# A change to a kernel

A Trainium2 kernel in raw Bass. Each change is traced through the code before it is run; then its result is given, and at the end why.

## The inputs

The reference program's inputs, by name, type and shape:

~~~text
dense_ctx: float32 [2048, 16]
ids: int32 [2048, 24]
tbl_0: float32 [125000, 16]
tbl_1: float32 [125000, 16]
tbl_2: float32 [125000, 16]
tbl_3: float32 [1250, 16]
tbl_4: float32 [12500, 16]
tbl_5: float32 [1250, 16]
tbl_6: float32 [12500, 16]
tbl_7: float32 [125000, 16]
tbl_8: float32 [125000, 16]
tbl_9: float32 [1000, 16]
tbl_10: float32 [125000, 16]
tbl_11: float32 [1250, 16]
tbl_12: float32 [12500, 16]
tbl_13: float32 [125000, 16]
tbl_14: float32 [125000, 16]
tbl_15: float32 [125000, 16]
tbl_16: float32 [125000, 16]
tbl_17: float32 [12500, 16]
tbl_18: float32 [12500, 16]
tbl_19: float32 [1000, 16]
tbl_20: float32 [125000, 16]
tbl_21: float32 [12500, 16]
tbl_22: float32 [125000, 16]
tbl_23: float32 [1000, 16]
W_top1: float32 [208, 512]
b_top1: float32 [512]
W_top2: float32 [512, 256]
b_top2: float32 [256]
W_top3: float32 [256, 1]
L0_rec_W0: float32 [576, 64]
L0_rec_W1: float32 [1536, 64]
L0_rec_W2: float32 [1536, 64]
~~~

## The kernel

This version passes the check below. Parts that the changes do not touch are left out, as marked.

~~~python
from contextlib import ExitStack
import concourse.bass as bass
from concourse import mybir
F32 = mybir.dt.float32
F32R = mybir.dt.float32r
I32 = mybir.dt.int32
U32 = mybir.dt.uint32
ALU = mybir.AluOpType
ACT = mybir.ActivationFunctionType
AX = mybir.AxisListType
B, F, D, H, DENSE = 2048, 24, 16, 64, 16
T1, T2 = 512, 256
TB = 128
TILES = B // TB
SLOTS = 2 * TILES
SB = TB // 2
COLS = SB * D
BLK = COLS // 2
BB = BLK // D
CH = COLS // 128
CB = 64 // D
G = BLK // 128
GC = BLK // 64
SH = 15
SHC = 5
ONE = SHC * F
KX = 3 * F
FC = F // 2
GF = F + 1
HG, FG = 16, 8
HGS, FGS = H // HG, F // FG
STEPS = HGS * FGS
NZ = 6
MOST = F - 3
GP = 4
PAIRED = 8
GROUPS = SLOTS // GP
NB = B // 512
HALF = 256
TURNED = 2 * F
PICKS = [2 * ONE, F, 128]
def tower(nc, x):
    with ExitStack() as ctx:
        def sb(name, shape, dt=F32):
            return ctx.enter_context(nc.sbuf_tensor(name, shape, dt))
        def sem(name):
            return ctx.enter_context(nc.semaphore(name))
# ... lines 48 to 57 left out
        w1 = sb("w1", [128, STEPS, H])
        w2 = sb("w2", [128, F, H])
        wt1a = sb("wt1a", [2 * H, T1])
        wt1b = sb("wt1b", [H + DENSE, T1])
        wt2 = sb("wt2", [128, T1 // 128, T2])
        wt3 = sb("wt3", [128, T2 // 128])
        bt1 = sb("bt1", [128, T1 // 128])
        bt2 = sb("bt2", [128, T2 // 128])
        ident = sb("ident", [128, 128])
        field = sb("field", [128, 2 * F])
        pair_sums = sb("pair_sums", [128, 3, ONE], F32R)
        wide = sb("wide", [128, FGS, 128], F32R)
        own_row = sb("own_row", [128, CB])
        idx = sb("idx", [128, TILES, F], I32)
        emb = sb("emb", [TB, 2, F, D])
        parts = sb("parts", [TB, D, 64], F32R)
        rows_of = sb("rows_of", [128, HGS, 128])
        emb_t = sb("emb_t", [TB, 2, D, F])
        x0p = sb("x0p", [128, 2, 2, BLK], F32R)
        squares = sb("squares", [128, 3, COLS])
        x1 = sb("x1", [128, 2, BLK])
        x1w = sb("x1w", [128, 2, HGS, COLS])
# ... lines 80 to 91 left out
        ring = [ctx.enter_context(nc.psum_tensor(f"ring{i}", [128, 2, BLK], F32)) for i in range(2)]
        acc = [ctx.enter_context(nc.psum_tensor(f"acc{i}", [128, BLK], F32)) for i in range(2)]
        pair = ctx.enter_context(nc.psum_tensor("misc", [128, 2, BLK], F32))
        misc = [pair[:, i, :] for i in range(2)]
        ident_in, w0_in, weights_in = sem("ident_in"), sem("w0_in"), sem("weights_in")
        ids_in = [sem(f"ids_in{i}") for i in range(2)]
        gathered, gathered_most = [sem(f"gathered{i}") for i in range(2)], sem("gathered_most")
        field_step, picks_done = sem("field_step"), sem("picks_done")
        pads_zeroed = sem("pads_zeroed")
        w0_added, pairs_turned, pairs_copied, mix_done = sem("w0_added"), sem("pairs_turned"), sem("pairs_copied"), sem("mix_done")
        w0_mixed, w0_copied, ones_done = sem("w0_mixed"), sem("w0_copied"), sem("ones_done")
        fold_done, third_copied = sem("fold_done"), sem("third_copied")
        hi_done, lo_done = sem("hi_done"), sem("lo_done")
        turned, turn_copied = sem("turned"), sem("turn_copied")
        half_turned = sem("half_turned")
        hi_half, lo_half, turn_half = sem("hi_half"), sem("lo_half"), sem("turn_half")
        first_copied, turn_helped = sem("first_copied"), sem("turn_helped")
        x1_spread, x1w_spread = sem("x1_spread"), sem("x1w_spread")
        sums_ready, squared = sem("sums_ready"), sem("squared")
        x1_ready, x1_copied, x1_summed = sem("x1_ready"), sem("x1_copied"), sem("x1_summed")
        x1w_in = [[sem(f"x1w_in{i}{h}") for h in range(HGS)] for i in range(2)]
        x0w_ready, multiplied, contracted = sem("x0w_ready"), sem("multiplied"), sem("contracted")
        x2_copied, x2t_ready, x2t_copied = sem("x2_copied"), sem("x2t_ready"), sem("x2t_copied")
        emb_t_done = sem("emb_t_done")
        emb_t_stored = [sem(f"emb_t_stored{i}") for i in range(2)]
# ... lines 117 to 121 left out
        mm2_ready, h2_done = sem("mm2_ready"), sem("h2_done")
        mm3_ready, y_done = sem("mm3_ready"), sem("y_done")
        stored = sem("stored")
        LAST = SLOTS - 1
        x0_rows = bass.AP(x["x0_rows"].tensor, 0, [[D * F, B], [1, D * F]])
        def x1_bank(p):
            return acc[0 if p == 2 else (p + 1) % 2]
        def squares_of(p, c):
            if p < PAIRED:
                return 3 * p + c + 1
            return 3 * PAIRED + 5 * ((p - PAIRED) // 2) + 3 * (p % 2) + c + 1
        def thirds_of(p):
            return (p - PAIRED) // 2 + 1
        def stores_of(t):
            return 16 * (t // 2 + 1)
        def diags_of(q):
            return 16 * CB * (q // 2 + 1)
        def gathers_of(t):
            return 16 * F * (t // 2 + 1) - (0 if t % 2 else 16 * MOST)
        def products_of(n):
            return HGS * (n + 1)
        def loads_of(q):
            return 32 * (q // 2 + q % 2)
        def tile_turned_in(q):
            if q in (2, 4):
                return q // 2 + 1
            return (q + 3) // 2 if q % 2 == 1 and q >= 5 and (q + 3) // 2 < TILES else None
        def sums_of(q):
            return None if q == 0 or q + 2 >= SLOTS else "late" if q in (2, 4) else "plain"
        block = ctx.enter_context(nc.Block())
        @block.sync
        def _(sp):
            sp.dma_start(idx[:, 0, :], x["ids"][0:TB, :]).then_inc(ids_in[0], 16)
            sp.dma_start(ident[:, :], x["picks"][:, -128:]).then_inc(ident_in, 16)
            sp.dma_start(idx[:, 1:, :], x["ids"][TB:, :].rearrange("(t p) f -> p t f", p=TB)).then_inc(ids_in[1], 16)
            sp.dma_start(w0a[:, :, :], x["w0_upper"].rearrange("(c p) o -> p c o", p=ONE)).then_inc(w0_in, 16)
            sp.dma_start(w0b[:, :, :], x["w0_lower"].rearrange("(c p) o -> p c o", p=ONE)).then_inc(w0_in, 16)
            sp.dma_start(unlike[:, :], x["unlike"]).then_inc(w0_in, 16)
            sp.dma_start(w1[:, :, :], x["w1"].rearrange("(c p) o -> p c o", p=128)).then_inc(weights_in, 16)
            for k in range(2):
                rows = x["w2"].rearrange("(f h) o -> h f o", h=H)
# ... lines 163 to 180 left out
            def store_emb_t(t):
                sp.wait_ge(emb_t_done, t + 1)
                sp.dma_start(x0_rows[t * TB:(t + 1) * TB, :], emb_t[:, t % 2, :, :].rearrange("p d f -> p (d f)"))\
                  .then_inc(emb_t_stored[t % 2], 16)
# ... lines 185 to 209 left out
        def _(pool):
            def gather(t):
                pool.wait_ge(ids_in[min(t, 1)], 16)
                if t >= 2:
                    pool.wait_ge(lo_done, t - 1)
                    pool.wait_ge(emb_t_done, t - 1)
                for f in range(F):
                    nc.gpsimd.indirect_dma_start(
                        out=emb[:, t % 2, f, :], out_offset=None, in_=x["tables"][f],
                        in_offset=bass.IndirectOffsetOnAxis(ap=idx[:, t, f:f + 1].bitcast(U32), axis=0),
                    ).then_inc(gathered_most if t == 0 and f < MOST else gathered[t % 2], 16)
            for t in range(TILES):
                gather(t)
        @block.scalar
        def _(act):
            copy = ACT.Copy
            def split_hi(t):
                act.wait_ge(gathered[t % 2], gathers_of(t))
                act.wait_ge(turned, t)
                nc.scalar.activation(parts[:, :, 0:F], emb[:, t % 2].rearrange("p f d -> p d f"), copy).then_inc(hi_done, 1)
            def copy_turned(t):
                act.wait_ge(turned, t + 1)
                for r in range(4):
                    for odd in range(2):
                        rows = pair[64 * odd:64 * odd + TURNED].rearrange("p k (j r g b) -> p r g (k j) b", r=4, g=GC, b=CB)
                        cols = x0p[64 * (r % 2):64 * (r % 2) + TURNED, t % 2, r // 2, :]
                        last = nc.scalar.activation(cols.rearrange("p (g j e b) -> p e g j b", g=GC, e=2, b=CB)[:, odd],
                                                    rows[:, r], copy)
                    if r == 1:
                        last.then_inc(half_turned, 1)
                last.then_inc(turn_copied, 1)
            def square(p, c, b):
                act.wait_ge(sums_ready, squares_of(p, c))
                if c == 0 and p > 0:
                    act.wait_ge(x1_ready, p)
                height = 128 if c == 2 and p >= PAIRED else ONE
                sums = (pair if b is None else ring[b])[0:height]
                nc.scalar.activation(squares[0:height, c, :], sums.rearrange("p k c -> p (k c)"), ACT.Square)\
                    .then_inc(squared, 1)
            def copy_x1(p):
                act.wait_ge(x1_ready, p + 1)
                if p == 2:
                    act.wait_ge(x1_spread, HGS)
                if p >= 3:
                    for h in range(HGS):
                        act.wait_ge(x1w_in[p % 2][h], loads_of(p - 2))
                if p >= 2:
                    act.wait_ge(x1_summed, p - 1)
                nc.scalar.activation(x1[:, p % 2, :], x1_bank(p)[:, :], copy).then_inc(x1_copied, 1)
            def copy_third(p, b):
                act.wait_ge(x1_ready, p + 1)
                if p > PAIRED:
                    act.wait_ge(x1_copied, p)
                nc.scalar.activation(third[:, :], ring[b][:, 0, :], copy).then_inc(third_copied, 1)
            def copy_x1w(h, out):
                act.wait_ge(x1_spread, h + 1)
                nc.scalar.activation(x1w[:, 0, h, :], out.rearrange("p k c -> p (k c)"), copy).then_inc(x1w_spread, 1)
            def copy_x2(q):
                act.wait_ge(contracted, STEPS * (q + 1))
                if q >= 1:
                    act.wait_ge(x2t_ready, q)
                nc.scalar.activation(x2[:, :], acc[q % 2][:, :], copy).then_inc(x2_copied, 1)
            def copy_x2t(q):
                act.wait_ge(x2t_ready, q + 1)
                if q >= 1:
                    act.wait_ge(gram_ready, q)
                nc.scalar.activation(x2t[:, :, :, :].rearrange("p g k o -> p (g k o)"), misc[1][:, :], copy).then_inc(x2t_copied, 1)
            def turn_emb(t):
                act.wait_ge(gathered[t % 2], gathers_of(t))
                if t >= 2:
                    act.wait_ge(emb_t_stored[t % 2], stores_of(t - 2))
                nc.scalar.activation(emb_t[:, t % 2, :, :], emb[:, t % 2].rearrange("p f d -> p d f"), copy).then_inc(emb_t_done, 1)
# ... lines 282 to 290 left out
            def copy_z2(g):
                rows = z12[:, g * GP * SB:(g + 1) * GP * SB].rearrange("p (s k b) -> p k s b", k=2, b=BB)
                act.wait_ge(gram_copied, 2 * GP * (g + 1))
                for k in range(2):
                    last = nc.scalar.activation(rows[0:H, k], gram[H * k:H * k + H, 0, :].rearrange("p (s b) -> p s b", b=BB), copy)
                last.then_inc(z2_copied, 1)
# ... lines 297 to 319 left out
            def hidden2(nb, b):
                for m in range(2):
                    act.wait_ge(mm2_ready, 2 * nb + m + 1)
                    if m == 0 and nb >= 1:
                        act.wait_ge(mm3_ready, nb)
                    nc.scalar.activation(h2[:, m, :], ring[b][:, m, :], ACT.Relu, bias=bt2[:, m:m + 1]).then_inc(h2_done, 1)
            def copy_y(nb, b):
                act.wait_ge(mm3_ready, nb + 1)
                for k in range(2):
                    nc.scalar.activation(y[H * k:H * k + 1, nb, :], ring[b][H * k:H * k + 1, 0, 0:256], copy).then_inc(y_done, 1)
# ... lines 330 to 390 left out
            def hidden1_half(last, m):
                cols = slice(last * HALF, (last + 1) * HALF)
                act.wait_ge(mm1_ready, 4 * (NB - 1 + last) + m + 1)
                if m == 0 and last == 0:
                    act.wait_ge(mm2_ready, 2 * (NB - 1))
                nc.scalar.activation(h1[:, m, cols], ring[m // 2][:, m % 2, 0:HALF], ACT.Relu, bias=bt1[:, m:m + 1]).then_inc(h1_done, 1)
            def hidden2_half(last, m):
                cols = slice(last * HALF, (last + 1) * HALF)
                act.wait_ge(mm2_ready, 2 * (NB - 1 + last) + m + 1)
                if m == 0 and last == 0:
                    act.wait_ge(mm3_ready, NB - 1)
                nc.scalar.activation(h2[:, m, cols], ring[0][:, m, 0:HALF], ACT.Relu, bias=bt2[:, m:m + 1]).then_inc(h2_done, 1)
            def copy_y_half(last):
                act.wait_ge(mm3_ready, NB + last)
                nc.scalar.activation(y[H * last:H * last + 1, NB - 1, :], acc[0][H * last:H * last + 1, 0:HALF], copy).then_inc(y_done, 1)
            act.wait_ge(pairs_turned, 1)
            act.wait_ge(pads_zeroed, 5)
            for c in range(3):
                last = nc.scalar.activation(mix[:, c, ::SHC], ring[0][0:ONE, 0, c * F:(c + 1) * F], copy, scale=-0.5)
            last.then_inc(pairs_copied, 1)
            act.wait_ge(w0_added, 3)
            nc.scalar.activation(w0[:, 1:3, :], w0a[:, 1:3, :], copy, scale=0.5)
            act.wait_ge(w0_mixed, 1)
            nc.scalar.activation(w0[:, 0, :], ring[0][0:ONE, 1, 0:H], copy)
            nc.scalar.activation(w0_pair[:, :], ring[1][:, 0, 0:H], copy, scale=0.5).then_inc(w0_copied, 1)
            act.wait_ge(gathered_most, 16 * MOST)
            act.wait_ge(gathered[0], gathers_of(0))
            for half in range(2):
                cols = slice(half * D // 2, (half + 1) * D // 2)
                nc.scalar.activation(parts[:, cols, 0:F], emb[:, 0].rearrange("p f d -> p d f")[:, cols], copy)\
                    .then_inc(hi_done if half else hi_half, 1)
            act.wait_ge(turn_half, 1)
            for r in range(4):
                for odd in range(2):
                    rows = misc[0][64 * odd:64 * odd + TURNED].rearrange("p (j r g b) -> p r g j b", r=4, g=GC, b=CB)[:, r]
                    cols = x0p[64 * (r % 2):64 * (r % 2) + TURNED, 0, r // 2, :]
                    last = nc.scalar.activation(cols.rearrange("p (g k j e b) -> p k e g j b", g=GC, k=2, e=2, b=CB)[:, 0, odd], rows, copy)
                if r == 1:
                    last.then_inc(first_copied, 1)
            last.then_inc(turn_copied, 1)
            square(0, 0, 0)
            square(0, 1, 1)
            square(0, 2, 0)
            copy_x1(0)
            for h in range(HGS):
                copy_x1w(h, ring[1] if h % 2 else pair)
            for c in range(3):
                square(1, c, None)
            copy_x1(1)
# ... lines 440 to 477 left out
        def _(dve):
            def split_lo(t):
                dve.wait_ge(hi_done, t + 1)
                nc.vector.tensor_tensor(parts[:, :, F:2 * F], emb[:, t % 2].rearrange("p f d -> p d f"),
                                        parts[:, :, 0:F].bitcast(F32), ALU.subtract).then_inc(lo_done, 1)
# ... lines 483 to 494 left out
            def add_third(p):
                dve.wait_ge(third_copied, thirds_of(p))
                dve.wait_ge(x1_ready, p + 1)
                for h in range(HGS):
                    dve.wait_ge(x1w_in[p % 2][h], loads_of(p - 2))
                dve.wait_ge(x1_summed, p - 1)
                nc.vector.tensor_tensor(x1[:, p % 2, :], x1_bank(p)[:, :], third[:, :], ALU.add).then_inc(x1_copied, 1)
            def sum_x1(p):
                dve.wait_ge(x1_copied, p + 1)
                nc.vector.tensor_reduce(sum1[:, p * BB:(p + 1) * BB], x1[:, p % 2, :].rearrange("p (g d b) -> p g b d", d=D, b=CB),
                                        AX.X, ALU.add).then_inc(x1_summed, 1)
            def add_odd(g):
                dve.wait_ge(z2_copied, g + 1)
                dve.wait_ge(out2_copied, 2 * g + 2)
                rows = z12[H:2 * H, g * GP * SB:(g + 1) * GP * SB].rearrange("p (s k b) -> p s k b", k=2, b=BB)
                sums = odd_sums[H:2 * H, :, :].rearrange("p k (s b) -> p s k b", b=BB)
                nc.vector.tensor_tensor(rows, rows, sums, ALU.add).then_inc(z12_done, 1)
            def slot(q):
                t = tile_turned_in(q)
                for s in range(STEPS):
                    product(q, s)
                    if s == 3 and q > GP and q % GP == 1:
                        add_odd(q // GP - 1)
                    if s == 3 and t is not None and t > 4:
                        split_lo(t)
                    if s == 5 and t is not None and t <= 4:
                        split_lo(t)
                    if s == 0 and q == 1:
                        split_lo(1)
                    if s == 7 and q < 2:
                        sum_x1(q)
                    if s == 11 and q == 1:
                        sum_x1(2)
                    if s == 7 and 2 <= q < LAST:
                        sum_x1(q + 1)
                if q % 2 == 1 and PAIRED <= q + 2 < SLOTS:
                    add_third(q + 2)
            nc.vector.memset(parts[:, :, 2 * F:64].bitcast(F32), 0.0).then_inc(pads_zeroed, 1)
            nc.vector.memset(mix[:, :, :], 0.0).then_inc(pads_zeroed, 1)
            nc.vector.memset(diag[:, :, :, :, :], 0.0).then_inc(pads_zeroed, 1)
            for k in range(2):
                nc.vector.memset(x0p[64 * k + 32:64 * k + 64].bitcast(F32), 0.0).then_inc(pads_zeroed, 1)
            dve.wait_ge(ident_in, 16)
            nc.vector.tensor_tensor(field[:, 0:F], ident[:, 0:F], ident[:, F:2 * F], ALU.add).then_inc(field_step, 1)
            nc.vector.tensor_tensor(field[:, F:2 * F], ident[:, 64:64 + F], ident[:, 64 + F:64 + 2 * F], ALU.add).then_inc(field_step, 1)
            dve.wait_ge(field_step, 2)
            nc.vector.tensor_tensor(field[:, 0:F], field[:, 0:F], field[:, F:2 * F], ALU.add).then_inc(field_step, 1)
            dve.wait_ge(field_step, 3)
            nc.vector.tensor_copy(field[:, F:2 * F], field[:, 0:F]).then_inc(field_step, 1)
            dve.wait_ge(field_step, 4)
            dve.wait_ge(pads_zeroed, 3)
            for c in range(3):
                picked = pair_sums[:, c, :].rearrange("p (f k) -> p k f", k=SHC)
                for k in range(SHC):
                    if c == 0 and k == 0:
                        nc.vector.tensor_copy(picked[:, k, :], field[:, 0:F])
                    else:
                        first = SHC * c + k
                        nc.vector.tensor_tensor(picked[:, k, :], field[:, 0:F], field[:, first:first + F], ALU.add)
            nc.vector.memset(third_sums[:, :, :].bitcast(F32), 0.0).then_inc(pads_zeroed, 1)
            dve.wait_ge(pads_zeroed, 6)
            for j in range(2):
                for k in range(2):
                    first = 64 * j + F * k
                    nc.vector.tensor_tensor(third_sums[:, j, first:first + F], field[:, 0:F],
                                            field[:, 2 * SHC + k:2 * SHC + k + F], ALU.add)
                first = 64 * j + 2 * F
                nc.vector.tensor_tensor(third_sums[:, j, first:first + FC], field[:, 0:FC], field[:, FC:F], ALU.add)
            shifted = ident[0:ONE, 0:ONE].rearrange("p (f k) -> p k f", k=SHC)
            nc.vector.memset(fold[:, :], 0.0).then_inc(pads_zeroed, 1)
            dve.wait_ge(pads_zeroed, 7)
            for j in range(2):
                for k in range(2):
                    first, shift = 64 * j + F * k, 2 * SHC + k
                    nc.vector.tensor_tensor(fold[:, first:first + F - shift], shifted[:, k, 0:F - shift], shifted[:, 4 - k, shift:F], ALU.add)
                    nc.vector.tensor_tensor(fold[:, first + F - shift:first + F], shifted[:, k, F - shift:F], shifted[:, 4 - k, 0:shift], ALU.add)
                first = 64 * j + 2 * F
                nc.vector.tensor_tensor(fold[:, first:first + FC], shifted[:, 2, 0:FC], shifted[:, 2, FC:F], ALU.add).then_inc(fold_done, 1)
            for f in range(FGS):
                nc.vector.tensor_copy(wide[:, f, :].rearrange("p (h f) -> p h f", f=FG),
                                      field[:, f * FG:(f + 1) * FG].unsqueeze(1).broadcast_to([128, HG, FG])).then_inc(picks_done, 1)
            for k in range(2):
                for h in range(HGS):
# ... lines 578 to 581 left out
            nc.vector.tensor_reduce(own_row[:, :], ident[:, :].rearrange("p (d b) -> p b d", b=CB), AX.X, ALU.add)\
                .then_inc(ones_done, 1)
            dve.wait_ge(w0_in, 48)
            nc.vector.scalar_tensor_tensor(w0a[:, 0, :], w0b[:, 0, :], unlike[:, 0:1], w0a[:, 0, :], ALU.mult, ALU.add)\
                .then_inc(w0_added, 1)
            nc.vector.tensor_tensor(w0a[:, 1, :], w0a[:, 1, :], w0b[:, 1, :], ALU.add).then_inc(w0_added, 1)
            nc.vector.tensor_scalar(own_part[:, :], unlike[:, :], -1.0, 1.5, ALU.mult, ALU.add).then_inc(w0_added, 1)
            dve.wait_ge(w0_added, 3)
            dve.wait_ge(pairs_copied, 1)
            nc.vector.scalar_tensor_tensor(mix[:, 0, :], ident[0:ONE, 0:ONE], own_part[:, 0:1], mix[:, 0, :], ALU.mult, ALU.add)\
                .then_inc(mix_done, 1)
            dve.wait_ge(ones_done, 1)
            for s in range(2):
                nc.vector.tensor_copy(diag[:, s, :, :, 0], own_row[:, :].unsqueeze(1).broadcast_to([128, CH, CB]))\
                    .then_inc(ones_done, 1)
            for half in range(2):
                cols = slice(half * D // 2, (half + 1) * D // 2)
                dve.wait_ge(hi_done if half else hi_half, 1)
                nc.vector.tensor_tensor(parts[:, cols, F:2 * F], emb[:, 0].rearrange("p f d -> p d f")[:, cols],
                                        parts[:, cols, 0:F].bitcast(F32), ALU.subtract).then_inc(lo_done if half else lo_half, 1)
            dve.wait_ge(turned, 1)
            for r in range(4):
                for odd in range(2):
                    rows = misc[1][64 * odd:64 * odd + TURNED].rearrange("p (j r g b) -> p r g j b", r=4, g=GC, b=CB)[:, r]
                    cols = x0p[64 * (r % 2):64 * (r % 2) + TURNED, 0, r // 2, :]
                    last = nc.vector.tensor_copy(cols.rearrange("p (g k j e b) -> p k e g j b", g=GC, k=2, e=2, b=CB)[:, 1, odd], rows)
                if r % 2 == 1:
                    last.then_inc(turn_helped, 1)
            for q in range(SLOTS):
                slot(q)
            add_odd(GROUPS - 1)
        @block.tensor
        def _(pe):
            def turn(t):
                if t == 0:
                    pe.wait_ge(lo_half, 1)
                else:
                    pe.wait_ge(lo_done, t + 1)
                flat = pair.rearrange("p k c -> p (k c)")
                order = ident.rearrange("p (c b r) -> p c r b", r=2, b=CB)
                for j in range(D // 2):
                    if t == 0 and j == D // 4:
                        m.then_inc(turn_half, 1)
                        pe.wait_ge(lo_done, 1)
                    m = nc.tensor.transpose(flat[:, j * 128:(j + 1) * 128].rearrange("p (c r b) -> p c r b", r=2, b=CB),
                                            parts[:, 2 * j:2 * j + 2, :].rearrange("b e p -> b (e p)").bitcast(F32), order)
                m.then_inc(turned, 1)
            def spread_x0(n):
                q, f = n // FGS, n % FGS
                for k in range(2):
                    rows = slice(64 * k, 64 * k + TURNED)
                    m = nc.tensor.matmul(ring[n % 2][:, k, :], wide[rows, f, :], x0p[rows, q // 2 % 2, q % 2, :], start=True, stop=True)
                m.then_inc(x0w_ready, 1)
            def spread_x1(h, out):
                for k in range(2):
                    m = nc.tensor.matmul(out[:, k, :], rows_of[64 * k:64 * k + 64, h, :], x1[64 * k:64 * k + 64, 0, :], start=True, stop=True)
                m.then_inc(x1_spread, 1)
            def add_pairs(p, c, b):
                sums = pair if b is None else ring[b]
                for k in range(2):
                    rows = slice(64 * k, 64 * k + TURNED)
                    m = nc.tensor.matmul(sums[0:ONE, k, :], pair_sums[rows, c, :], x0p[rows, p // 2 % 2, p % 2, :], start=True, stop=True)
                m.then_inc(sums_ready, 1)
            def layer1(p, c):
                pe.wait_ge(squared, squares_of(p, c))
                last = 1 if p >= PAIRED and p % 2 == 1 else 2
                for k in range(2):
                    m = nc.tensor.matmul(x1_bank(p)[H * k:H * k + H, :], w0[:, c, :], squares[0:ONE, c, k * BLK:(k + 1) * BLK],
                                         start=c == 0, stop=c == last)
                if c == last:
                    m.then_inc(x1_ready, 1)
            def add_third_pairs(p, b):
                for j in range(2):
                    for k in range(2):
                        rows = slice(64 * k, 64 * k + TURNED)
                        m = nc.tensor.matmul(ring[b][:, k, :], third_sums[rows, j, :], x0p[rows, p // 2 % 2, j, :], start=j == 0, stop=j == 1)
                m.then_inc(sums_ready, 1)
            def layer1_thirds(p, b):
                pe.wait_ge(squared, squares_of(p, 2))
                for k in range(2):
                    for j in range(2):
# ... lines 663 to 667 left out
            def contract(q, s):
                pe.wait_ge(multiplied, STEPS * q + s + 1)
                h, f = s % HGS, s // HGS
                z = prod[:, (STEPS * q + s) % NZ, :]
                for k in range(2):
                    m = nc.tensor.matmul(acc[q % 2][H * k:H * k + H, :], w1[:, h * FGS + f, :], z[:, k * BLK:(k + 1) * BLK],
                                         start=s == 0, stop=s == STEPS - 1)
                m.then_inc(contracted, 1)
            def turn_x2(q):
                pe.wait_ge(x2_copied, q + 1)
                for g in range(G):
                    m = nc.tensor.transpose(misc[1][:, g * 128:(g + 1) * 128], x2[:, g * 128:(g + 1) * 128], ident[:, :])
                m.then_inc(x2t_ready, 1)
            def gram_of(q):
                width = CB * GF
                pe.wait_ge(diag_in[q % 2], diags_of(q))
                for g in range(G):
                    for part in range(2):
                        rows = slice(64 * part, 64 * part + 64)
                        for k in range(2):
                            m = nc.tensor.matmul(misc[part][H * k:H * k + H, g * width:(g + 1) * width], x2t[rows, g, k, :],
                                                 diag[rows, q % 2, k * G + g, :, :], start=True, stop=True)
                m.then_inc(gram_ready, 1)
            def sum_group(g):
                for c in range(FC):
                    for k in range(2):
                        rows = slice(H * k, H * k + H)
                        for odd in range(2):
                            f = 2 * c + odd
                            m = nc.tensor.matmul(misc[k][H * odd:H * odd + H, 0:GP * BB], w2[rows, f, :], gram[rows, 1 + f, :],
                                                 start=c == 0, stop=c == FC - 1)
                m.then_inc(out2_ready, 1)
# ... lines 700 to 719 left out
            def top1_half(last, m):
                cols = slice((2 * (NB - 1) + last) * HALF, (2 * (NB - 1) + last + 1) * HALF)
                out = ring[m // 2][:, m % 2, 0:HALF]
                nc.tensor.matmul(out, wt1a[:, m * 128:(m + 1) * 128], z12[:, cols], start=True, stop=False)
                nc.tensor.matmul(out, wt1b[:, m * 128:(m + 1) * 128], z0d[:, cols], start=False, stop=True).then_inc(mm1_ready, 1)
# ... lines 725 to 738 left out
            def slot(q):
# ... lines 740 to 834 left out
                if t is not None:
                    pe.wait_ge(turn_copied, t + 1)
                    gram_of(q - 1)
                if late:
                    layer1(p, 0)
                    pe.wait_ge(squared, 3 * p + 2)
                    add_pairs(p, 2, n % 2)
                contract(q, 10)
# ... lines 843 to 849 left out
                elif late or plain and not second:
                    layer1(p, 2)
                contract(q, 11)
                if late and q >= GP:
                    pe.wait_ge(gram_copied, 2 * q)
                    sum_group(q // GP - 1)
            def slot_one():
                turn(1)
                contract(1, 0)
                contract(1, 1)
                pe.wait_ge(multiplied, products_of(2))
                spread_x0(4)
                contract(1, 2)
                contract(1, 3)
                pe.wait_ge(turn_copied, 2)
                add_pairs(2, 0, None)
                pe.wait_ge(multiplied, products_of(3))
                add_pairs(2, 1, 1)
                contract(1, 4)
                pe.wait_ge(squared, 7)
                add_pairs(2, 2, None)
                pe.wait_ge(x2_copied, 1)
                layer1(2, 0)
                pe.wait_ge(squared, 8)
                spread_x0(5)
                layer1(2, 1)
                layer1(2, 2)
                contract(1, 5)
                turn_x2(0)
                contract(1, 6)
                contract(1, 7)
                pe.wait_ge(multiplied, products_of(4))
                add_pairs(3, 0, 0)
                contract(1, 8)
                pe.wait_ge(x1_copied, 3)
                pe.wait_ge(x2t_copied, 1)
                layer1(3, 0)
                add_pairs(3, 1, None)
                spread_x0(6)
                contract(1, 9)
                pe.wait_ge(squared, 11)
                add_pairs(3, 2, None)
                contract(1, 10)
                layer1(3, 1)
                contract(1, 11)
                layer1(3, 2)
                gram_of(0)
            pe.wait_ge(picks_done, FGS + 2 * HGS)
            for c in range(3):
                m = nc.tensor.transpose(ring[0][0:ONE, 0, c * F:(c + 1) * F], pair_sums[0:F, c, :].bitcast(F32), ident[0:F, 0:F])
            m.then_inc(pairs_turned, 1)
            pe.wait_ge(mix_done, 1)
            for c in range(3):
                m = nc.tensor.matmul(ring[0][0:ONE, 1, 0:H], mix[:, c, :], w0a[:, c, :], start=c == 0, stop=c == 2)
            pe.wait_ge(fold_done, 2)
            m = nc.tensor.matmul(ring[1][:, 0, 0:H], fold[:, :], w0a[:, 2, :], start=True, stop=True)
            m.then_inc(w0_mixed, 1)
            pe.wait_ge(weights_in, 16 * 11)
            pe.wait_ge(gathered_most, 16 * MOST)
            for k in range(4):
                nc.tensor.matmul(acc[1][:, :], ident[:, :], w1[:, 0:8, :].rearrange("p c o -> p (c o)"), start=True, stop=True)
            turn(0)
            pe.wait_ge(w0_copied, 1)
            pe.wait_ge(first_copied, 1)
            pe.wait_ge(turn_helped, 1)
            add_pairs(0, 0, 0)
            add_pairs(0, 1, 1)
            pe.wait_ge(squared, 1)
            add_pairs(0, 2, 0)
            for c in range(3):
                layer1(0, c)
            spread_x0(0)
            pe.wait_ge(x1_copied, 1)
            pe.wait_ge(turn_copied, 1)
            pe.wait_ge(turn_helped, 2)
            spread_x1(0, pair)
            spread_x1(1, ring[1])
            pe.wait_ge(x1w_spread, 1)
            spread_x1(2, pair)
            pe.wait_ge(x1w_spread, 2)
            spread_x1(3, ring[1])
            pe.wait_ge(x1w_spread, 3)
            add_pairs(1, 0, None)
            pe.wait_ge(x1w_spread, 4)
            spread_x0(1)
            for c in range(1, 3):
                pe.wait_ge(squared, 3 + c)
                add_pairs(1, c, None)
                layer1(1, c - 1)
            layer1(1, 2)
            pe.wait_ge(ones_done, 3)
            slot(0)
            slot_one()
            for q in range(2, SLOTS):
                slot(q)
            pe.wait_ge(z12_done, GROUPS - 1)
            pe.wait_ge(z0_copied, NB)
            pe.wait_ge(multiplied, STEPS * SLOTS)
            top1_half(0, 0)
            top1_half(0, 1)
# ... lines 950 to 967 left out
    one = np.stack([row_f[:, None] == (f + k + SHC * c)[None, :] % F for c in range(2)], axis=1)
# ... lines 969 to 976 left out
def unordered_pairs(np):
    c, f, k = np.meshgrid(np.arange(3), np.arange(F), np.arange(SHC), indexing="ij")
    g = (f + k + SHC * c) % F
    return (f * F + g).reshape(-1), (g * F + f)[0:2].reshape(-1)
def kernel(**inputs):
# ... lines 982 to 986 left out
    w1 = np.asarray(inputs["L0_rec_W1"]).reshape(FGS, FG, HGS, HG, H).transpose(2, 0, 3, 1, 4).reshape(F * H, H)
# ... lines 988 to 996 left out
    aps = {n: nc.dram_tensor(f"in_{n}", a.shape, mybir.dt.from_np(a.dtype), kind="ExternalInput").ap()
# ... lines 998 to 1000 left out
    aps["x0_rows"] = rows = nc.dram_tensor("x0_rows", (F + SH - 1, stride), F32, kind="Internal").ap()
    aps["x0_windows"] = bass.AP(rows.tensor, 0, [[stride, F + 2 * SHC], [stride, SHC], [1, B * D]])
    aps["x1_rows"] = nc.dram_tensor("x1_rows", (2, H, COLS), F32, kind="Internal").ap()
    aps["out"] = nc.dram_tensor("out", (B, 1), F32, kind="ExternalOutput").ap()
# ... lines 1005 to 1008 left out
~~~

## The check

Each version is built for the chip and then run in the instruction-level simulator with its race detector on. The run must end, and the outputs must be finite and agree with the reference within bounds. A version can fail by a data race, a semaphore race, a deadlock, NaN or inf, wrong values, a read of memory that it has not written, or a refusal by the build. The simulator fills memory that was never written with NaN and refuses most reads of bytes that still belong to an earlier tile. The race detector takes semaphore waits and drains, with what follows from them, as order. Queue order serves between TensorE's matmuls and transposes, except in the row-tile case below; on another engine it does not order a compute instruction's write after an earlier compute instruction's read, whatever the distance. It also counts as data races, when nothing orders them, two engines on one PSUM bank and 32-partition quadrant, reads included; two matmuls from different row tiles of one tiling mode into one bank and quadrant; and two Pool instructions in which different Q7 cores both read or both write the same 16 partitions, the cores being counted from each operand's start partition. A wait on an engine's compute instruction covers its earlier compute instructions. Most reads of SBUF or PSUM bytes last written under another tensor's name are refused, padding included.

## Change 1, to the kernel above

~~~diff
--- before.py
+++ after.py
@@ -31,13 +31,19 @@
 HGS, FGS = H // HG, F // FG
 STEPS = HGS * FGS
 NZ = 6
-MOST = F - 3
+SMALL = (3, 5, 11, 9, 19, 23)
+TALL = 125
+HOTS = (10, 10, 10, 8, 8, 8)
+PICKS_OF = (6, 4)
 GP = 4
 PAIRED = 8
 GROUPS = SLOTS // GP
 NB = B // 512
 HALF = 256
 TURNED = 2 * F
+NS = len(SMALL)
+MOST = F - NS - 3
+LAST_BUT = [f for f in range(F) if f not in SMALL][MOST]
 PICKS = [2 * ONE, F, 128]
 def tower(nc, x):
     with ExitStack() as ctx:
@@ -64,6 +70,11 @@
         bt1 = sb("bt1", [128, T1 // 128])
         bt2 = sb("bt2", [128, T2 // 128])
         ident = sb("ident", [128, 128])
+        tables = sb("tables", [TALL, NS, (HOTS[0] + 1) * D])
+        places = sb("places", [TALL, HOTS[0] + HOTS[-1]], I32)
+        place = sb("place", [TALL, HOTS[0] + HOTS[-1]])
+        ids_wide = sb("ids_wide", [TB, 2, NS, TALL])
+        small_t = sb("small_t", [128, 2, TB])
         field = sb("field", [128, 2 * F])
         pair_sums = sb("pair_sums", [128, 3, ONE], F32R)
         wide = sb("wide", [128, FGS, 128], F32R)
@@ -96,6 +107,9 @@
         ident_in, w0_in, weights_in = sem("ident_in"), sem("w0_in"), sem("weights_in")
         ids_in = [sem(f"ids_in{i}") for i in range(2)]
         gathered, gathered_most = [sem(f"gathered{i}") for i in range(2)], sem("gathered_most")
+        tables_in, places_done, place_copied, tables_padded = sem("tables_in"), sem("places_done"), sem("place_copied"), sem("tables_padded")
+        ids_widened, ids_spread, ids_matched = sem("ids_widened"), sem("ids_spread"), sem("ids_matched")
+        small_ready, small_copied, small_turned, small_done = sem("small_ready"), sem("small_copied"), sem("small_turned"), sem("small_done")
         field_step, picks_done = sem("field_step"), sem("picks_done")
         pads_zeroed = sem("pads_zeroed")
         w0_added, pairs_turned, pairs_copied, mix_done = sem("w0_added"), sem("pairs_turned"), sem("pairs_copied"), sem("mix_done")
@@ -107,7 +121,7 @@
         hi_half, lo_half, turn_half = sem("hi_half"), sem("lo_half"), sem("turn_half")
         first_copied, turn_helped = sem("first_copied"), sem("turn_helped")
         x1_spread, x1w_spread = sem("x1_spread"), sem("x1w_spread")
-        sums_ready, squared = sem("sums_ready"), sem("squared")
+        sums_ready, squared, squared_too = sem("sums_ready"), sem("squared"), sem("squared_too")
         x1_ready, x1_copied, x1_summed = sem("x1_ready"), sem("x1_copied"), sem("x1_summed")
         x1w_in = [[sem(f"x1w_in{i}{h}") for h in range(HGS)] for i in range(2)]
         x0w_ready, multiplied, contracted = sem("x0w_ready"), sem("multiplied"), sem("contracted")
@@ -125,7 +139,7 @@
         LAST = SLOTS - 1
         x0_rows = bass.AP(x["x0_rows"].tensor, 0, [[D * F, B], [1, D * F]])
         def x1_bank(p):
-            return acc[0 if p == 2 else (p + 1) % 2]
+            return acc[1 if p == 1 else 0 if p == 2 else (p + 1) % 2]
         def squares_of(p, c):
             if p < PAIRED:
                 return 3 * p + c + 1
@@ -137,7 +151,13 @@
         def diags_of(q):
             return 16 * CB * (q // 2 + 1)
         def gathers_of(t):
-            return 16 * F * (t // 2 + 1) - (0 if t % 2 else 16 * MOST)
+            return 16 * F * (t // 2 + 1) - 16 * (PICKS_OF[1] if t % 2 else NS + MOST)
+        def spread_of(t, i):
+            ids = acc[0] if t == 1 else ring[0].rearrange("p k c -> p (k c)")
+            return ids[0:TALL, i * TB:(i + 1) * TB]
+        def hots_of(i):
+            first = sum(HOTS[:i]) * TB
+            return x1w.rearrange("p a h c -> p (a h c)")[0:TALL, first:first + HOTS[i] * TB].rearrange("p (c b) -> p c b", b=TB)
         def products_of(n):
             return HGS * (n + 1)
         def loads_of(q):
@@ -214,10 +234,14 @@
                     pool.wait_ge(lo_done, t - 1)
                     pool.wait_ge(emb_t_done, t - 1)
                 for f in range(F):
+                    if t < 2 and f in SMALL[:PICKS_OF[t]]:
+                        continue
                     nc.gpsimd.indirect_dma_start(
                         out=emb[:, t % 2, f, :], out_offset=None, in_=x["tables"][f],
                         in_offset=bass.IndirectOffsetOnAxis(ap=idx[:, t, f:f + 1].bitcast(U32), axis=0),
-                    ).then_inc(gathered_most if t == 0 and f < MOST else gathered[t % 2], 16)
+                    ).then_inc(gathered_most if t == 0 and f < LAST_BUT else gathered[t % 2], 16)
+            nc.gpsimd.iota(places[:, 0:HOTS[0]], pattern=[[1, HOTS[0]]], base=0, channel_multiplier=HOTS[0]).then_inc(places_done, 1)
+            nc.gpsimd.iota(places[:, HOTS[0]:], pattern=[[1, HOTS[-1]]], base=0, channel_multiplier=HOTS[-1]).then_inc(places_done, 1)
             for t in range(TILES):
                 gather(t)
         @block.scalar
@@ -225,6 +249,8 @@
             copy = ACT.Copy
             def split_hi(t):
                 act.wait_ge(gathered[t % 2], gathers_of(t))
+                if t == 1:
+                    act.wait_ge(small_done, 7)
                 act.wait_ge(turned, t)
                 nc.scalar.activation(parts[:, :, 0:F], emb[:, t % 2].rearrange("p f d -> p d f"), copy).then_inc(hi_done, 1)
             def copy_turned(t):
@@ -245,7 +271,7 @@
                 height = 128 if c == 2 and p >= PAIRED else ONE
                 sums = (pair if b is None else ring[b])[0:height]
                 nc.scalar.activation(squares[0:height, c, :], sums.rearrange("p k c -> p (k c)"), ACT.Square)\
-                    .then_inc(squared, 1)
+                    .then_inc(squared, 2 if p == 0 and c == 2 else 1)
             def copy_x1(p):
                 act.wait_ge(x1_ready, p + 1)
                 if p == 2:
@@ -403,8 +429,23 @@
             def copy_y_half(last):
                 act.wait_ge(mm3_ready, NB + last)
                 nc.scalar.activation(y[H * last:H * last + 1, NB - 1, :], acc[0][H * last:H * last + 1, 0:HALF], copy).then_inc(y_done, 1)
+            def copy_small(t):
+                act.wait_ge(small_ready, 2 * t + 1)
+                nc.scalar.activation(small_t[:, 0, :], ring[1][:, 0, 0:TB], copy).then_inc(small_copied, 1)
+                if PICKS_OF[t] > 4:
+                    act.wait_ge(small_ready, 2)
+                    nc.scalar.activation(small_t[0:64, 1, :], ring[1][0:64, 1, 0:TB], copy).then_inc(small_copied, 1)
+                act.wait_ge(small_turned, t + 1)
+                for first, step, j, n in ((3, 2, 0, 2), (11, 1, 2, 1), (9, 1, 3, 1), (19, 4, 4, 2)):
+                    if j < PICKS_OF[t]:
+                        block = misc[0][:, j * 32:(j + n) * 32].rearrange("p (f d) -> p f d", d=32)
+                        nc.scalar.activation(emb[:, t, first:first + (n - 1) * step + 1:step, :], block[:, :, 0:D], copy).then_inc(small_done, 1)
+            act.wait_ge(tables_padded, 2)
+            for i, f in enumerate(SMALL):
+                act.dma_start(tables[:, i, 0:HOTS[i] * D], x["tables"][f].rearrange("(p c) d -> p (c d)", p=TALL)).then_inc(tables_in, 16)
+            copy_small(0)
             act.wait_ge(pairs_turned, 1)
-            act.wait_ge(pads_zeroed, 5)
+            act.wait_ge(pads_zeroed, 3)
             for c in range(3):
                 last = nc.scalar.activation(mix[:, c, ::SHC], ring[0][0:ONE, 0, c * F:(c + 1) * F], copy, scale=-0.5)
             last.then_inc(pairs_copied, 1)
@@ -413,8 +454,10 @@
             act.wait_ge(w0_mixed, 1)
             nc.scalar.activation(w0[:, 0, :], ring[0][0:ONE, 1, 0:H], copy)
             nc.scalar.activation(w0_pair[:, :], ring[1][:, 0, 0:H], copy, scale=0.5).then_inc(w0_copied, 1)
+            copy_small(1)
             act.wait_ge(gathered_most, 16 * MOST)
             act.wait_ge(gathered[0], gathers_of(0))
+            act.wait_ge(small_done, 4)
             for half in range(2):
                 cols = slice(half * D // 2, (half + 1) * D // 2)
                 nc.scalar.activation(parts[:, cols, 0:F], emb[:, 0].rearrange("p f d -> p d f")[:, cols], copy)\
@@ -429,8 +472,7 @@
                     last.then_inc(first_copied, 1)
             last.then_inc(turn_copied, 1)
             square(0, 0, 0)
-            square(0, 1, 1)
-            square(0, 2, 0)
+            square(0, 2, None)
             copy_x1(0)
             for h in range(HGS):
                 copy_x1w(h, ring[1] if h % 2 else pair)
@@ -519,7 +561,7 @@
                         split_lo(t)
                     if s == 5 and t is not None and t <= 4:
                         split_lo(t)
-                    if s == 0 and q == 1:
+                    if s == 10 and q == 0:
                         split_lo(1)
                     if s == 7 and q < 2:
                         sum_x1(q)
@@ -529,11 +571,31 @@
                         sum_x1(q + 1)
                 if q % 2 == 1 and PAIRED <= q + 2 < SLOTS:
                     add_third(q + 2)
+            def widen_ids(t):
+                dve.wait_ge(ids_in[t], 16)
+                for i, first, step, n in ((0, 3, 2, 2), (2, 11, 1, 1), (3, 9, 1, 1), (4, 19, 4, 2)):
+                    if i < PICKS_OF[t]:
+                        ids = idx[:, t, first:first + (n - 1) * step + 1:step]
+                        nc.vector.tensor_copy(ids_wide[:, t, i:i + n, :], ids.unsqueeze(2).broadcast_to([TB, n, TALL])).then_inc(ids_widened, 1)
+            def match_ids(t):
+                if t == 1:
+                    dve.wait_ge(small_ready, 2)
+                dve.wait_ge(ids_spread, t + 1)
+                for i in range(PICKS_OF[t]):
+                    rows = place[:, 0:HOTS[0]] if HOTS[i] == HOTS[0] else place[:, HOTS[0]:]
+                    nc.vector.tensor_tensor(hots_of(i), spread_of(t, i).unsqueeze(1).broadcast_to([TALL, HOTS[i], TB]),
+                                            rows.unsqueeze(2).broadcast_to([TALL, HOTS[i], TB]), ALU.is_equal).then_inc(ids_matched, 1)
+            for k in range(2):
+                nc.vector.memset(tables[:, 3 * k:3 * k + 3, HOTS[3 * k] * D:(HOTS[3 * k] + 1) * D], 0.0).then_inc(tables_padded, 1)
             nc.vector.memset(parts[:, :, 2 * F:64].bitcast(F32), 0.0).then_inc(pads_zeroed, 1)
             nc.vector.memset(mix[:, :, :], 0.0).then_inc(pads_zeroed, 1)
+            widen_ids(0)
+            dve.wait_ge(places_done, 2)
+            nc.vector.tensor_copy(place[:, :], places[:, :]).then_inc(place_copied, 1)
             nc.vector.memset(diag[:, :, :, :, :], 0.0).then_inc(pads_zeroed, 1)
-            for k in range(2):
-                nc.vector.memset(x0p[64 * k + 32:64 * k + 64].bitcast(F32), 0.0).then_inc(pads_zeroed, 1)
+            widen_ids(1)
+            dve.wait_ge(place_copied, 1)
+            match_ids(0)
             dve.wait_ge(ident_in, 16)
             nc.vector.tensor_tensor(field[:, 0:F], ident[:, 0:F], ident[:, F:2 * F], ALU.add).then_inc(field_step, 1)
             nc.vector.tensor_tensor(field[:, F:2 * F], ident[:, 64:64 + F], ident[:, 64 + F:64 + 2 * F], ALU.add).then_inc(field_step, 1)
@@ -552,7 +614,7 @@
                         first = SHC * c + k
                         nc.vector.tensor_tensor(picked[:, k, :], field[:, 0:F], field[:, first:first + F], ALU.add)
             nc.vector.memset(third_sums[:, :, :].bitcast(F32), 0.0).then_inc(pads_zeroed, 1)
-            dve.wait_ge(pads_zeroed, 6)
+            dve.wait_ge(pads_zeroed, 4)
             for j in range(2):
                 for k in range(2):
                     first = 64 * j + F * k
@@ -562,7 +624,7 @@
                 nc.vector.tensor_tensor(third_sums[:, j, first:first + FC], field[:, 0:FC], field[:, FC:F], ALU.add)
             shifted = ident[0:ONE, 0:ONE].rearrange("p (f k) -> p k f", k=SHC)
             nc.vector.memset(fold[:, :], 0.0).then_inc(pads_zeroed, 1)
-            dve.wait_ge(pads_zeroed, 7)
+            dve.wait_ge(pads_zeroed, 5)
             for j in range(2):
                 for k in range(2):
                     first, shift = 64 * j + F * k, 2 * SHC + k
@@ -594,6 +656,7 @@
             for s in range(2):
                 nc.vector.tensor_copy(diag[:, s, :, :, 0], own_row[:, :].unsqueeze(1).broadcast_to([128, CH, CB]))\
                     .then_inc(ones_done, 1)
+            match_ids(1)
             for half in range(2):
                 cols = slice(half * D // 2, (half + 1) * D // 2)
                 dve.wait_ge(hi_done if half else hi_half, 1)
@@ -607,6 +670,9 @@
                     last = nc.vector.tensor_copy(cols.rearrange("p (g k j e b) -> p k e g j b", g=GC, k=2, e=2, b=CB)[:, 1, odd], rows)
                 if r % 2 == 1:
                     last.then_inc(turn_helped, 1)
+            dve.wait_ge(sums_ready, 2)
+            sums = ring[1][0:ONE].rearrange("p k c -> p (k c)")
+            nc.vector.tensor_tensor(squares[0:ONE, 1, :], sums, sums, ALU.mult).then_inc(squared_too, 1)
             for q in range(SLOTS):
                 slot(q)
             add_odd(GROUPS - 1)
@@ -643,7 +709,8 @@
                     m = nc.tensor.matmul(sums[0:ONE, k, :], pair_sums[rows, c, :], x0p[rows, p // 2 % 2, p % 2, :], start=True, stop=True)
                 m.then_inc(sums_ready, 1)
             def layer1(p, c):
-                pe.wait_ge(squared, squares_of(p, c))
+                if p > 0 or c != 1:
+                    pe.wait_ge(squared, squares_of(p, c))
                 last = 1 if p >= PAIRED and p % 2 == 1 else 2
                 for k in range(2):
                     m = nc.tensor.matmul(x1_bank(p)[H * k:H * k + H, :], w0[:, c, :], squares[0:ONE, c, k * BLK:(k + 1) * BLK],
@@ -853,8 +920,32 @@
                 if late and q >= GP:
                     pe.wait_ge(gram_copied, 2 * q)
                     sum_group(q // GP - 1)
+            def slot_zero():
+                pe.wait_ge(x1w_spread, 3)
+                add_pairs(1, 0, None)
+                contract(0, 0)
+                pe.wait_ge(x1w_spread, 4)
+                spread_x0(1)
+                pe.wait_ge(squared, 4)
+                add_pairs(1, 1, None)
+                layer1(1, 0)
+                pe.wait_ge(squared, 5)
+                add_pairs(1, 2, None)
+                layer1(1, 1)
+                layer1(1, 2)
+                contract(0, 1)
+                contract(0, 2)
+                pe.wait_ge(multiplied, products_of(0))
+                spread_x0(2)
+                for s in range(3, 8):
+                    contract(0, s)
+                pe.wait_ge(multiplied, products_of(1))
+                spread_x0(3)
+                for s in range(8, STEPS):
+                    contract(0, s)
             def slot_one():
                 turn(1)
+                pe.wait_ge(x1_copied, 2)
                 contract(1, 0)
                 contract(1, 1)
                 pe.wait_ge(multiplied, products_of(2))
@@ -894,6 +985,39 @@
                 contract(1, 11)
                 layer1(3, 2)
                 gram_of(0)
+            def spread_ids(t):
+                pe.wait_ge(ids_widened, 7 if t else 4)
+                pe.wait_ge(ident_in, 16)
+                for i in range(PICKS_OF[t]):
+                    m = nc.tensor.matmul(spread_of(t, i), ids_wide[:, t, i, :], ident[:, :], start=True, stop=True)
+                m.then_inc(ids_spread, 1)
+            def pick_small(t):
+                if t == 0:
+                    pe.wait_ge(tables_in, 16 * NS)
+                else:
+                    pe.wait_ge(small_copied, 2)
+                for first in range(0, PICKS_OF[t], 2):
+                    pe.wait_ge(ids_matched, NS * t + first + 2)
+                    for c in range(HOTS[0]):
+                        for i in (first, first + 1):
+                            if c < HOTS[i]:
+                                m = nc.tensor.matmul(ring[1][32 * (i % 4):32 * (i % 4) + 32, i // 4, 0:TB], tables[:, i, c * D:(c + 2) * D],
+                                                     hots_of(i)[:, c, :], start=c == 0, stop=c == HOTS[i] - 1)
+                    if first >= 2:
+                        m.then_inc(small_ready, 1)
+            def turn_small(t):
+                if t > 0:
+                    pe.wait_ge(small_done, 4)
+                pe.wait_ge(small_copied, 2 * t + 1)
+                m = nc.tensor.transpose(misc[0][:, 0:128], small_t[:, 0, :], ident[:, :])
+                if PICKS_OF[t] > 4:
+                    pe.wait_ge(small_copied, 2)
+                    m = nc.tensor.transpose(misc[0][:, 128:192], small_t[0:64, 1, :], ident[0:64, 0:64])
+                m.then_inc(small_turned, 1)
+            spread_ids(0)
+            spread_ids(1)
+            pick_small(0)
+            turn_small(0)
             pe.wait_ge(picks_done, FGS + 2 * HGS)
             for c in range(3):
                 m = nc.tensor.transpose(ring[0][0:ONE, 0, c * F:(c + 1) * F], pair_sums[0:F, c, :].bitcast(F32), ident[0:F, 0:F])
@@ -904,41 +1028,35 @@
             pe.wait_ge(fold_done, 2)
             m = nc.tensor.matmul(ring[1][:, 0, 0:H], fold[:, :], w0a[:, 2, :], start=True, stop=True)
             m.then_inc(w0_mixed, 1)
+            pick_small(1)
+            turn_small(1)
             pe.wait_ge(weights_in, 16 * 11)
             pe.wait_ge(gathered_most, 16 * MOST)
-            for k in range(4):
-                nc.tensor.matmul(acc[1][:, :], ident[:, :], w1[:, 0:8, :].rearrange("p c o -> p (c o)"), start=True, stop=True)
+            nc.tensor.matmul(acc[1][:, :], ident[:, :], w1[:, 0:8, :].rearrange("p c o -> p (c o)"), start=True, stop=True)
+            pe.wait_ge(small_done, 7)
             turn(0)
             pe.wait_ge(w0_copied, 1)
             pe.wait_ge(first_copied, 1)
             pe.wait_ge(turn_helped, 1)
             add_pairs(0, 0, 0)
             add_pairs(0, 1, 1)
-            pe.wait_ge(squared, 1)
-            add_pairs(0, 2, 0)
-            for c in range(3):
-                layer1(0, c)
+            pe.wait_ge(turn_copied, 1)
+            pe.wait_ge(turn_helped, 2)
+            add_pairs(0, 2, None)
+            layer1(0, 0)
+            pe.wait_ge(squared_too, 1)
+            layer1(0, 1)
+            layer1(0, 2)
             spread_x0(0)
             pe.wait_ge(x1_copied, 1)
-            pe.wait_ge(turn_copied, 1)
-            pe.wait_ge(turn_helped, 2)
             spread_x1(0, pair)
             spread_x1(1, ring[1])
             pe.wait_ge(x1w_spread, 1)
             spread_x1(2, pair)
             pe.wait_ge(x1w_spread, 2)
             spread_x1(3, ring[1])
-            pe.wait_ge(x1w_spread, 3)
-            add_pairs(1, 0, None)
-            pe.wait_ge(x1w_spread, 4)
-            spread_x0(1)
-            for c in range(1, 3):
-                pe.wait_ge(squared, 3 + c)
-                add_pairs(1, c, None)
-                layer1(1, c - 1)
-            layer1(1, 2)
+            slot_zero()
             pe.wait_ge(ones_done, 3)
-            slot(0)
             slot_one()
             for q in range(2, SLOTS):
                 slot(q)
~~~

### Trace

1. The hunks, in order.
 - Constants: SMALL, HOTS, PICKS_OF, MOST = 24-6-3 = 15, LAST_BUT.
 - SBUF: `tables`, `places`, `place`, `ids_wide`, `small_t`. New semaphores, with `squared_too`.
 - `x1_bank` is rewritten. `gathers_of` changes. `spread_of` uses ring[0] or acc[0]; `hots_of` uses x1w.
 - Pool skips small fields for t<2 and adds two iotas.
 - ACT: `split_hi(1)` waits small_done 7; square(0,2) adds 2; `copy_small`, six table DMAs, pads_zeroed 5 becomes 3; square(0,1) is removed and square(0,2) reads pair.
 - DVE: `split_lo(1)` moves to q=0, s=10; `widen_ids`, `match_ids`; the x0p memsets go; pads_zeroed 6 and 7 become 4 and 5; a PSUM square for c=1 is added.
 - PE: `layer1(0,1)` drops its squared wait; `slot_zero`; x1_copied 2 in slot_one; `spread_ids`, `pick_small`, `turn_small`; a shorter warmup and a reordered startup.

2. Does `x1_bank` change a bank? p=0 gives acc[1], p=1 gives acc[1] (formerly acc[0]), p=2 gives acc[0], p=3 gives acc[0]. With p=1 in acc[1], contract(0,·) can use acc[0] while layer1(1,·) runs. PE waited x1_copied 1 before spread_x1, so acc[1] is free for p=1. contract(1,0) on acc[1] follows the added x1_copied 2. Closed.

3. Gather counts. Non-small fields are 0,1,2,4,6,7,8,10,12..18,20,21,22, which is 18 of them; entry 15 is 20. Below 20 there are 15, so gathered_most reaches 240 = 16*MOST. Fields 20,21,22 give 48; gathers_of(0) = 384-16*21 = 48. t=1 has 20 gathers, and gathers_of(1) = 384-64 = 320. t=2: 768-336 = 432 = 48+384. t=14 and t=15 follow the same step of 384. Counts agree.

4. Do the id and place steps line up? widen_ids(0) makes 4 increments, widen_ids(1) makes 3 (i=0,2,3), total 7, as `7 if t else 4` asks. Slices 3:6:2 give 3,5 and 19:24:4 give 19,23. The iotas give 10p+c and 8p+c, and the DMA's "(p c) d" uses the same row numbering. The real heights of the tables are in the printed list of inputs: 1250 = 125*10 for fields 3, 5 and 11, and 1000 = 125*8 for 9, 19 and 23. `place` is copied under place_copied before match_ids(0).

5. One-hot space: 3*10*128 + 3*8*128 = 6912 of the 8192 columns of x1w. match_ids(1) overwrites entries 0..3 after small_ready 2, when pick_small(0) has finished. ids_matched is 6, then 10; the waits are 2,4,6 and 8,10. ACT's later copy_x1w follows its own wait on small_ready 3, which PE posts after ids_matched 10. Closed.

6. Tables: width 176. For i<3, c=9 reads 144:176, and 160:176 is zeroed. For i=3..5, c=7 reads 112:144, and 128:144 is zeroed. The DMAs follow tables_padded 2, and PE follows tables_in 96. No unwritten byte.

7. pick_small(0): i=0..3 go to four quadrants of ring[1] bank 0, i=4,5 to bank 1. Interleaved pairs lie in separate quadrants, so each start clears only its own bits. small_ready is 1 after first=2 and 2 after first=4. ACT reads bank 0 while PE writes bank 1: different banks. turn_small(0) waits small_copied 1 and 2, so the fold matmul into ring[1] afterwards does not overrun that read.

8. Next use of ring[1] bank 0. PE's code is:
 `m = nc.tensor.matmul(ring[1][:, 0, 0:H], fold[:, :], w0a[:, 2, :], ...)`, `m.then_inc(w0_mixed, 1)`, `pick_small(1)`.
 ACT reads that result: `act.wait_ge(w0_mixed, 1)`, a copy from ring[0], then `nc.scalar.activation(w0_pair[:, :], ring[1][:, 0, 0:H], copy, scale=0.5).then_inc(w0_copied, 1)`.
 pick_small(1) writes `ring[1][32 * (i % 4):..., 0, 0:TB]` for i=0..3, which is all four quadrants, columns 0..127, covering the 64 columns ACT reads.
 What makes PE wait for that read? `pe.wait_ge(small_copied, 2)`: both increments come from copy_small(0), earlier on ACT than the w0_pair copy. `pe.wait_ge(ids_matched, 8)`: posted by DVE in match_ids(1).

9. Could DVE carry the order? Before match_ids(1) it waits for w0_in, w0_added 3, pairs_copied 1, ones_done 1, then small_ready 2 and ids_spread 2. pairs_copied is posted by ACT before the w0 copies, and the others come from DMA, DVE or PE. None follows w0_copied. The only printed PE wait on w0_copied stands after turn(0), behind pick_small(1). The operand reads of pick_small(1) (tables, x1w) do not depend on w0 either. The order is therefore open: the matmul may start while ACT reads or before it. The Trainium skill's PSUM page states that TensorE writing and ScalarE reading one bank and quadrant collide, and that such access must be guarded by semaphore per bank and quadrant. This is a race.

10. The other changed places. The DVE square `tensor_tensor(squares[0:ONE, 1, :], sums, sums, ALU.mult)` takes both tensor inputs from ring[1]. The Trainium skill's PSUM page allows a VectorE instruction one PSUM tensor input; a second is read as zeros with no error reported. On the chip that gives wrong squares for c=1, p=0. Whether the builder refuses it is not shown. Its ordering holds: sums_ready 2 before it, squared_too before layer1(0,1), and ring[1] is next written by spread_x1(1) after x1_copied 1, itself after layer1(0,1).

11. squared: 1 after square(0,0), 3 after square(0,2); layer1(0,0) needs 1 and layer1(0,2) needs 3, and p=1 gives 4,5,6. add_pairs(0,2,None) overwrites pair after turn_copied 1 and turn_helped 2. pads_zeroed now ends at 5: parts, mix, diag, third_sums, fold, and the waits 3,4,5 match. Printed readers of x0p stop at row 64k+48, and those rows are all written by the turned copies.

12. Deadlock check of the start: ACT's DMAs need tables_padded, DVE's first work. PE spread_ids needs ids_widened 7, before match_ids(0). small_ready 1 needs no later ACT work. copy_small(1) on ACT needs ids_matched 10, and DVE needs only pairs_copied, already posted. No cycle in printed lines. Parts of `product`, `slot` and the loads are left out and stay unjudged.

13. Weighing. The unordered overwrite of ring[1] bank 0 by pick_small(1) against ACT's w0_pair copy follows wholly from printed lines and occurs at startup, before the square with two PSUM inputs executes. That second fault would come first only if the builder rejects the operand pair, or show as wrong values otherwise. The forecast is a data race on PSUM, with a build refusal as the main alternative.

Verdict before the run: it fails with a data race (chance of passing: 4 in 100).

### Result

The version was refused by the build.

~~~text
AssertionError: tensor_tensor: in0 and in1 cannot both be in PSUM; an instruction reads at most one non-scalar input from PSUM (copy one to SBUF first)
  line 1123, in kernel: tower(nc, aps)
  line 519, in tower: @block.vector
  line 675, in _: nc.vector.tensor_tensor(squares[0:ONE, 1, :], sums, sums, ALU.mult).then_inc(squared_too, 1)
~~~

## Trying a fix

Step 10 found it: line 675 passes `sums`, a view of `ring[1]`, as in0 and in1 of `tensor_tensor`, which the message forbids. One operand must go through SBUF, ordered by `squared_too`. Steps 8 and 9's open overwrite needs `w0_copied` before `pick_small(1)`.

~~~diff
--- before.py
+++ after.py
@@ -673,5 +673,7 @@
             dve.wait_ge(sums_ready, 2)
             sums = ring[1][0:ONE].rearrange("p k c -> p (k c)")
-            nc.vector.tensor_tensor(squares[0:ONE, 1, :], sums, sums, ALU.mult).then_inc(squared_too, 1)
+            nc.vector.tensor_copy(squares[0:ONE, 1, :], sums).then_inc(squared_too, 1)
+            dve.wait_ge(squared_too, 1)
+            nc.vector.tensor_tensor(squares[0:ONE, 1, :], sums, squares[0:ONE, 1, :], ALU.mult).then_inc(squared_too, 1)
             for q in range(SLOTS):
                 slot(q)
@@ -1029,4 +1031,5 @@
             m = nc.tensor.matmul(ring[1][:, 0, 0:H], fold[:, :], w0a[:, 2, :], start=True, stop=True)
             m.then_inc(w0_mixed, 1)
+            pe.wait_ge(w0_copied, 1)
             pick_small(1)
             turn_small(1)
@@ -1045,5 +1048,5 @@
             add_pairs(0, 2, None)
             layer1(0, 0)
-            pe.wait_ge(squared_too, 1)
+            pe.wait_ge(squared_too, 2)
             layer1(0, 1)
             layer1(0, 2)
~~~

The product now has one PSUM and one SBUF input; the copy is waited for, and `layer1(0, 1)` waits for the second increment. The wait for `w0_copied` closes the `ring[1]` overwrite and cannot form a cycle, since ACT posts it before `copy_small(1)`. The main risk is a hidden fault: `split_lo(1)` moved to slot 0, and the ACT lines that feed it are left out. A pass is likely. Chance of passing: 80 in 100.

The patched version passed the check.

The passing run confirms that one PSUM and one SBUF input build, and that the outputs agree with the reference within the bounds; the patched version was not run on a chip. The patch cures the operand fault and keeps the square on VectorE, giving up its single instruction for two with a wait between them. The wait for `w0_copied` follows from the printed order, but no run tested it alone. Another place to mend is ScalarE, with `square(0, 1, 1)` restored, `square(0, 2, None)` adding 1 to `squared` again, and `layer1(0, 1)` waiting on `squared`; that takes back this part of the change.

## Why change 1 failed

The rule that decides the case is that a VectorE instruction takes at most one tensor input from PSUM; it comes from the Trainium skill's PSUM page, and the builder asserts it. Giving one view twice still makes two tensor inputs. The assertion is raised while the program is built, so no semaphore value or order of events enters. Before the change, `square(0, 1, 1)` protected this place: `ACT.Square` takes a single tensor input.

On a chip. The build refuses this version, so no program exists and nothing reaches a chip.

The trace in hindsight. Step 10 reached the cause and then left open whether the builder checks it. Step 13 went wrong in the ranking: it put a race that only a run can show ahead of an operand fault that depends on no schedule. The check builds each version first, and a refusal by the build is one of the failures it lists. Both operands were printed as PSUM views, so the refusal was the stronger forecast.

The second fault, in steps 8 and 9, stands on the printed waits. The refused build shows nothing about it, since nothing was run. The patched version does not have it, because PE now waits for the semaphore that the copy at risk posts. Its pass does not show that the race would have been reported without that wait.

To carry over. When an elementwise operation on a PSUM tile moves from ScalarE to a VectorE `tensor_tensor`, count its tensor inputs that lie in PSUM, the same view given twice included. If there are two, rank a build refusal above any race that needs a run.
